# Earlier starts in the fused layer kernel: first Q/K reloads, expert block loads, expert matmuls and GELU, with their waits re-chosen, and the residual base sums moved later

A Trainium2 kernel in raw Bass, reviewed for correctness before it was run.

## The reference

~~~python
import numpy as np
import jax
import jax.numpy as jnp
def _softmax(x, axis=-1):
    return jax.nn.softmax(x, axis=axis)
def _gelu(x):
    return jax.nn.gelu(x, approximate=True)
def _silu(x):
    return jax.nn.silu(x)
def _sigmoid(x):
    return jax.nn.sigmoid(x)
def _layernorm(x, axis=-1, eps=1e-05):
    m = jnp.mean(x, axis=axis, keepdims=True)
    v = jnp.var(x, axis=axis, keepdims=True)
    return (x - m) / jnp.sqrt(v + eps)
def _scatter_add(tgt, idx, src, axis=0):
    return tgt.at[idx].add(src)
def _segment_sum(src, seg, n):
    return jax.ops.segment_sum(src, seg, n)
kernel_name = 'mk_seq_preln_d1_jaxref_r8_15c86d'
def setup_inputs(seed: int=0):
    np.random.seed(seed)
    _w = jnp.asarray
    def _L0_attn_setup():
        import jax, jax.numpy as jnp
        import numpy as np
        DIM = 128
        DIM_INNER = 192
        BATCH = 4
        SEQ = 512
        def log_g(x):
            return jnp.where(x >= 0, jnp.log(jax.nn.relu(x) + 0.5), -jax.nn.softplus(-x))
        def associative_scan_log(log_coeffs, log_values):
            a_star = jnp.cumsum(log_coeffs, axis=1)
            log_h0_plus_b = jax.lax.cumlogsumexp(log_values - a_star, axis=1)
            return a_star + log_h0_plus_b
        def _reference_tuple_inner(x, W_hg, b_hg, W_out, b_out, h0):
            seq_len = x.shape[1]
            hg = jnp.einsum('bsd,ed->bse', x, W_hg) + b_hg
            hidden, gate = jnp.split(hg, 2, axis=-1)
            log_coeffs = -jax.nn.softplus(gate)
            log_z = -jax.nn.softplus(-gate)
            log_values = log_z + log_g(hidden)
            prev_log_hidden = jnp.broadcast_to(log_g(h0)[None, None, :], (x.shape[0], 1, h0.shape[0]))
            log_values = jnp.concatenate([prev_log_hidden, log_values], axis=1)
            log_coeffs = jnp.pad(log_coeffs, ((0, 0), (1, 0), (0, 0)))
            log_out = associative_scan_log(log_coeffs, log_values)
            out = jnp.exp(log_out[:, -seq_len:])
            next_hidden = out[:, -1:]
            next_log_hidden = log_out[:, -1:]
            y = jnp.einsum('bsd,ed->bse', out, W_out) + b_out
            return (y, next_hidden, next_log_hidden)
        key = jax.random.key(seed)
        ks = jax.random.split(key, 6)
        s_in = 1.0 / np.sqrt(DIM)
        s_out = 1.0 / np.sqrt(DIM_INNER)
        return {'x': jax.random.normal(ks[0], (BATCH, SEQ, DIM), jnp.float32), 'W_hg': jax.random.normal(ks[1], (2 * DIM_INNER, DIM), jnp.float32) * s_in, 'b_hg': jnp.zeros((2 * DIM_INNER,), jnp.float32), 'W_out': jax.random.normal(ks[2], (DIM, DIM_INNER), jnp.float32) * s_out, 'b_out': jnp.zeros((DIM,), jnp.float32), 'h0': jax.random.normal(ks[3], (DIM_INNER,), jnp.float32)}
    _L0_attn_in = _L0_attn_setup()
    def _L0_ffn_setup():
        import jax, jax.numpy as jnp
        import numpy as np
        B, S, D, H, E, F, K = (2, 128, 128, 16, 8, 512, 2)
        EPS = 1e-05
        def _layernorm(x, g, b):
            mu = jnp.mean(x, axis=-1, keepdims=True)
            var = jnp.mean(jnp.square(x - mu), axis=-1, keepdims=True)
            return (x - mu) * jax.lax.rsqrt(var + EPS) * g + b
        key = jax.random.key(seed)
        ks = jax.random.split(key, 12)
        w = lambda k, shape: jax.random.normal(k, shape, dtype=jnp.float32) * 0.02
        return {'x': jax.random.normal(ks[0], (B, S, D), dtype=jnp.float32), 'ln1_g': jnp.ones((D,), jnp.float32), 'ln1_b': jnp.zeros((D,), jnp.float32), 'ln2_g': jnp.ones((D,), jnp.float32), 'ln2_b': jnp.zeros((D,), jnp.float32), 'Wq': w(ks[1], (D, D)), 'Wk': w(ks[2], (D, D)), 'Wv': w(ks[3], (D, D)), 'Wo': w(ks[4], (D, D)), 'Wg': w(ks[5], (D, E)), 'W1': w(ks[6], (E, D, F)), 'b1': jnp.zeros((E, F), jnp.float32), 'W2': w(ks[7], (E, F, D)), 'b2': jnp.zeros((E, D), jnp.float32)}
    _L0_ffn_in = _L0_ffn_setup()
    _d = {'L0_attn_x': _L0_attn_in['x'], 'L0_attn_W_hg': _L0_attn_in['W_hg'], 'L0_attn_b_hg': _L0_attn_in['b_hg'], 'L0_attn_W_out': _L0_attn_in['W_out'], 'L0_attn_b_out': _L0_attn_in['b_out'], 'L0_attn_h0': _L0_attn_in['h0'], 'L0_ffn_ln1_g': _L0_ffn_in['ln1_g'], 'L0_ffn_ln1_b': _L0_ffn_in['ln1_b'], 'L0_ffn_ln2_g': _L0_ffn_in['ln2_g'], 'L0_ffn_ln2_b': _L0_ffn_in['ln2_b'], 'L0_ffn_Wq': _L0_ffn_in['Wq'], 'L0_ffn_Wk': _L0_ffn_in['Wk'], 'L0_ffn_Wv': _L0_ffn_in['Wv'], 'L0_ffn_Wo': _L0_ffn_in['Wo'], 'L0_ffn_Wg': _L0_ffn_in['Wg'], 'L0_ffn_W1': _L0_ffn_in['W1'], 'L0_ffn_b1': _L0_ffn_in['b1'], 'L0_ffn_W2': _L0_ffn_in['W2'], 'L0_ffn_b2': _L0_ffn_in['b2']}
    _x0 = _d['L0_attn_x']
    _d['L0_attn_x'] = jax.random.normal(jax.random.fold_in(jax.random.key(seed), 1), (32, 256, 128), dtype=_x0.dtype)
    del _x0
    return _d
def reference(L0_attn_x, L0_attn_W_hg, L0_attn_b_hg, L0_attn_W_out, L0_attn_b_out, L0_attn_h0, L0_ffn_ln1_g, L0_ffn_ln1_b, L0_ffn_ln2_g, L0_ffn_ln2_b, L0_ffn_Wq, L0_ffn_Wk, L0_ffn_Wv, L0_ffn_Wo, L0_ffn_Wg, L0_ffn_W1, L0_ffn_b1, L0_ffn_W2, L0_ffn_b2):
    def _L0_attn_ref(x, W_hg, b_hg, W_out, b_out, h0):
        import jax, jax.numpy as jnp
        import numpy as np
        DIM = 128
        DIM_INNER = 192
        BATCH = 4
        SEQ = 512
        def log_g(x):
            return jnp.where(x >= 0, jnp.log(jax.nn.relu(x) + 0.5), -jax.nn.softplus(-x))
        def associative_scan_log(log_coeffs, log_values):
            a_star = jnp.cumsum(log_coeffs, axis=1)
            log_h0_plus_b = jax.lax.cumlogsumexp(log_values - a_star, axis=1)
            return a_star + log_h0_plus_b
        def _reference_tuple_inner(x, W_hg, b_hg, W_out, b_out, h0):
            seq_len = x.shape[1]
            hg = jnp.einsum('bsd,ed->bse', x, W_hg) + b_hg
            hidden, gate = jnp.split(hg, 2, axis=-1)
            log_coeffs = -jax.nn.softplus(gate)
            log_z = -jax.nn.softplus(-gate)
            log_values = log_z + log_g(hidden)
            prev_log_hidden = jnp.broadcast_to(log_g(h0)[None, None, :], (x.shape[0], 1, h0.shape[0]))
            log_values = jnp.concatenate([prev_log_hidden, log_values], axis=1)
            log_coeffs = jnp.pad(log_coeffs, ((0, 0), (1, 0), (0, 0)))
            log_out = associative_scan_log(log_coeffs, log_values)
            out = jnp.exp(log_out[:, -seq_len:])
            next_hidden = out[:, -1:]
            next_log_hidden = log_out[:, -1:]
            y = jnp.einsum('bsd,ed->bse', out, W_out) + b_out
            return (y, next_hidden, next_log_hidden)
        return _reference_tuple_inner(x, W_hg, b_hg, W_out, b_out, h0)[0]
    def _L0_ffn_ref(x, ln1_g, ln1_b, ln2_g, ln2_b, Wq, Wk, Wv, Wo, Wg, W1, b1, W2, b2):
        import jax, jax.numpy as jnp
        import numpy as np
        B, S, D, H, E, F, K = (2, 128, 128, 16, 8, 512, 2)
        EPS = 1e-05
        def _layernorm(x, g, b):
            mu = jnp.mean(x, axis=-1, keepdims=True)
            var = jnp.mean(jnp.square(x - mu), axis=-1, keepdims=True)
            return (x - mu) * jax.lax.rsqrt(var + EPS) * g + b
        Bb, Ss, Dd = x.shape
        Dh = Dd // H
        h = _layernorm(x, ln1_g, ln1_b)
        q = (h @ Wq).reshape(Bb, Ss, H, Dh)
        k = (h @ Wk).reshape(Bb, Ss, H, Dh)
        v = (h @ Wv).reshape(Bb, Ss, H, Dh)
        scores = jnp.einsum('bqhd,bkhd->bhqk', q, k) / jnp.sqrt(jnp.float32(Dh))
        attn = jax.nn.softmax(scores, axis=-1)
        ctx = jnp.einsum('bhqk,bkhd->bqhd', attn, v).reshape(Bb, Ss, Dd)
        x = x + ctx @ Wo
        m = _layernorm(x, ln2_g, ln2_b)
        xt = m.reshape(-1, Dd)
        T = xt.shape[0]
        probs = jax.nn.softmax(xt @ Wg, axis=-1)
        wts, idx = jax.lax.top_k(probs, K)
        wts = wts / jnp.sum(wts, axis=-1, keepdims=True)
        h1 = jax.nn.gelu(jnp.einsum('td,edf->etf', xt, W1) + b1[:, None, :])
        ye = jnp.einsum('etf,efd->etd', h1, W2) + b2[:, None, :]
        sel = ye[idx, jnp.arange(T)[:, None], :]
        moe_out = jnp.sum(wts[..., None] * sel, axis=1).reshape(Bb, Ss, Dd)
        return x + moe_out
    x = L0_attn_x
    x = x + _L0_attn_ref(_layernorm(x, axis=-1), L0_attn_W_hg, L0_attn_b_hg, L0_attn_W_out, L0_attn_b_out, L0_attn_h0)
    x = x + _L0_ffn_ref(_layernorm(x, axis=-1), L0_ffn_ln1_g, L0_ffn_ln1_b, L0_ffn_ln2_g, L0_ffn_ln2_b, L0_ffn_Wq, L0_ffn_Wk, L0_ffn_Wv, L0_ffn_Wo, L0_ffn_Wg, L0_ffn_W1, L0_ffn_b1, L0_ffn_W2, L0_ffn_b2)
    return x
_drawn_inputs = setup_inputs
def setup_inputs(seed=0):
    import zlib
    import numpy as np
    out = dict(_drawn_inputs(seed))
    spreads = {'L0_attn_b_hg': (0.0, 0.1),
     'L0_attn_b_out': (0.0, 0.1),
     'L0_ffn_ln1_g': (1.0, 0.6),
     'L0_ffn_ln1_b': (0.0, 0.8),
     'L0_ffn_ln2_g': (1.0, 0.6),
     'L0_ffn_ln2_b': (0.0, 0.8),
     'L0_ffn_b1': (0.0, 0.8),
     'L0_ffn_b2': (0.0, 0.28)}
    factors = {'L0_attn_h0': 3.165,
     'L0_ffn_Wq': 8.0,
     'L0_ffn_Wk': 8.0,
     'L0_ffn_Wv': 3.4,
     'L0_ffn_Wo': 3.972,
     'L0_ffn_W1': 3.478,
     'L0_ffn_W2': 3.185}
    for name, (base, spread) in spreads.items():
        noise = np.random.default_rng([zlib.crc32(name.encode()), seed]).standard_normal(out[name].shape)
        drawn = base * np.exp(spread * noise) if base else spread * noise
        out[name] = jnp.asarray(drawn.astype(out[name].dtype))
    for name, factor in factors.items():
        out[name] = (out[name] * factor).astype(out[name].dtype)
    return out
~~~

## The kernel before

This version passed the check below.

Parts that the change does not touch are left out, as marked.

~~~python
from contextlib import ExitStack
import numpy as np
import concourse.bass as bass
from concourse import mybir
ALU = mybir.AluOpType
ACT = mybir.ActivationFunctionType
AX = mybir.AxisListType
F32 = mybir.dt.float32
F16 = mybir.dt.float16
I32 = mybir.dt.int32
U32 = mybir.dt.uint32
P = 128
D = 128
NB, SL = 32, 256
T = NB * SL
NT = T // P
NG = NT // 4
NO = NT // 8
DI = 192
HC = DI // 2
HK = 64
NCH = DI // HK
H, DH = 16, 8
NE, F = 8, 512
FC = F // P
BS = 256
SEQ0 = [0, NB // 2, NB]
TILE0 = [q * SL // P for q in SEQ0]
GRP0 = [q // 2 for q in SEQ0]
OCT0 = [q // 4 for q in SEQ0]
BLK0 = [0]
for q0, q1 in zip(SEQ0, SEQ0[1:]):
    BLK0.append(BLK0[-1] + -(-(2 * (q1 - q0) * SL // BS + NE - 1) // 4) * 4)
NBLK = BLK0[-1]
HN, HBLK = TILE0[1], BLK0[1]
EPS = 1e-5
MUL = 32.0
BIG = 3.0e38
C_ID = 0
C_TRI = C_ID + P
C_KEY = C_TRI + P
C_END = C_KEY + NE
def constants():
# ... lines 44 to 46 left out
    c[:, C_KEY:C_KEY + NE] = NE - np.arange(NE)
    blocks = np.arange(NBLK, dtype=np.float32)[None]
    edge = np.zeros((4, 4, 2, SL), np.float16)
    edge[:, :, 1, :] = MUL
    return c, edge.reshape(4, -1), blocks
def layer_kernel(nc, x, w_hg, b_hg, w_out, b_out, h0, g1, be1, g2, be2, wq, wk, wv, wo, wg, w1, b1,
                 w2, b2, const, const_sel, const_blk, out):
    x_tok = x.rearrange("b (m p) d -> p (b m) d", p=P)
    out_tok = out.rearrange("b (m p) d -> p (b m) d", p=P)
    xs = nc.dram_tensor("expert_in", (NBLK * BS, 2 * D), F16, kind="Internal").ap()
    ys = nc.dram_tensor("expert_out", (NBLK * BS, D), F32, kind="Internal").ap()
    hl_dram = nc.dram_tensor("qk_parts", (NB, P, 4, SL), F16, kind="Internal").ap()
    ctx = ExitStack()
    with ctx:
        def sb(name, shape, dt=F32):
            return ctx.enter_context(nc.sbuf_tensor(name, shape, dt))
        def sem(name):
            return ctx.enter_context(nc.semaphore(name))
        bank = [ctx.enter_context(nc.psum_tensor(f"bank{k}", [P, 512], F32)) for k in range(8)]
# ... lines 66 to 69 left out
        X = sb("X", [P, NT, D])
        HT = sb("HT", [P, T])
        HTS = HT[:, :].bitcast(F16).rearrange("p (c t) -> p c t", c=2)
        MH = HT[:, :].rearrange("p (n d) -> p n d", d=D)
        V32 = MH
        MHL = HT[:, :].bitcast(F16).rearrange("p (n d) -> p n d", d=2 * D)
        Z = sb("Z", [P, NT, D])
# ... lines 77 to 98 left out
        QK = [sb(f"QK{s}", [P, 4, 2, SL], F16) for s in range(4)]
        VA = [sb(f"VA{s}", [P, 16, 64]) for s in range(2)]
# ... lines 101 to 124 left out
        at[0] = 0
        hl = [view(2 * 4 * SL, F16).rearrange("p (b c t) -> p b c t", b=2, c=4) for _ in range(2)]
        htg = [view(2 * 512, F16).rearrange("p (c t) -> p c t", c=2) for _ in range(2)]
        at[0] = 0
        PT = [view(512) for _ in range(8)]
        CT = view(512).rearrange("p (a t) -> p a t", a=2)
# ... lines 131 to 133 left out
        CN = view(2 * D).rearrange("p (t d) -> p t d", t=2)
        CNT = view(SL)
# ... lines 136 to 140 left out
        MT = view(512)
        lgs = [view(HN * NE) for _ in range(2)]
        key, oh1, oh2, l2, cum = (view(HN * NE) for _ in range(5))
        by_token = [view(HN) for _ in range(9)]
        w_2, dif = by_token[5:7]
        tot, off, nblk, endb = (view(NE) for _ in range(4))
# ... lines 147 to 154 left out
        XT = [view(2 * BS, F16).rearrange("p (c t) -> p c t", c=2) for _ in range(4)]
        G32 = [view(FC * BS) for _ in range(2)]
        GH, GL = ([QK[s][:, 2 * k:2 * k + 2, :, :].rearrange("p a b t -> p (a b t)") for s in range(4)]
                  for k in range(2))
        YB = [view(2 * D).rearrange("p (h d) -> p h d", h=2) for _ in range(2)]
# ... lines 160 to 170 left out
        b2_ready = sem("b2_ready")
        x_in = [sem(f"x_in{k}") for k in range(NO)]
        dve_own = sem("dve_own")
        pool_own = sem("pool_own")
# ... lines 175 to 213 left out
        qkv_done = sem("qkv_done")
        hi_ready = sem("hi_ready")
        lo_ready = sem("lo_ready")
        v3_ready = sem("v3_ready")
        hl_out = [sem(f"hl_out{k}") for k in range(2)]
        qk_in = [sem(f"qk_in{k}") for k in range(4)]
        va_ready = sem("va_ready")
# ... lines 221 to 245 left out
        lg_read = sem("lg_read")
        cnt_read = sem("cnt_read")
        xh5a = sem("xh5a")
        xh5d = sem("xh5d")
# ... lines 250 to 252 left out
        base_ready = sem("base_ready")
        lg_done = sem("lg_done")
        tot_ready = sem("tot_ready")
        cnt_sum = sem("cnt_sum")
        dif_ready = sem("dif_ready")
        exp6 = sem("exp6")
        idx_ready = sem("idx_ready")
        tab_ready = sem("tab_ready")
        route_done = sem("route_done")
        scattered = [sem(f"scattered{k}") for k in range(2)]
# ... lines 263 to 281 left out
        NPAR = 24
        ROUTE0 = SEQ0[1] + 4
        LAST = NO - 1
# ... lines 285 to 289 left out
        LEAD = 26
# ... lines 291 to 296 left out
        def used(eng, sem_, n):
            if not isinstance(n, int) or n >= 1:
                eng.wait_ge(sem_, n)
        def blocks(eng, first, body, second_part=None):
            for b in range(first, 4):
                body(b, b % 4)
            cut = HBLK // 4 - 2
            for r0, r1 in ((1, cut), (cut, NBLK // 4 - 2)) if second_part else ((1, NBLK // 4 - 2),):
                if second_part and r0 == cut:
                    second_part()
                with eng.Fori(r0, r1) as r:
                    for q in range(4):
# ... lines 309 to 315 left out
        def _(sp):
# ... lines 317 to 335 left out
            sp.wait_ge(preset, 2)
            for r in range(4):
                sp.dma_start(bo32[32 * r:32 * r + 1, :], b_out).then_inc(bout_in, 16)
            load_x(6)
            load_x(7)
            for h in range(2):
                par(wout[64 * h:64 * h + 64, :, :], w_out.rearrange("(c r) d -> r c d", r=HK))
                per_channel(h, bhg, b_hg)
                per_channel(h, h0s[:, :].rearrange("p (a c) -> p a c", a=1), h0)
            for k, src in enumerate((g1, be1, g2, be2)):
                par(aff[:, k:k + 1], src)
            par(wos[:, :], wo)
            par(wgs[:, :], wg)
            more(blkn[:, :], const_blk)
            more(b1s[:, :], b1)
            for r in (0, 32):
                more(b2in[r:r + 1, :, :], b2.rearrange("(a e) d -> a e d", a=1))
            sp.wait_ge(x_in[NO - 1], 16)
            sp.wait_ge(zero_ready, 1)
            rows = NBLK * BS // P
            xz = xs.rearrange("(p r) d -> p (r d)", r=rows)
            for k in range(rows * D // 512):
                sp.dma_start(xz[:, 1024 * k:1024 * k + 1024], zero.bitcast(F16)).then_inc(rows_clear, 16)
            sp.wait_ge(qk_zero, 4)
            for s in range(4):
                sp.dma_start(QK[s][31::32, :, :, :].rearrange("j g c t -> j (g c t)"), const_sel).then_inc(edge_in, 16)
            for i in range(NG):
                sp.wait_ge(hi_ready, i + 1)
                sp.wait_ge(lo_ready, i + 1)
                sp.dma_start(hl_dram[2 * i:2 * i + 2].rearrange("b p c t -> p b (c t)"),
                             hl[i % 2].rearrange("p b c t -> p b (c t)")).then_inc(hl_out[i % 2], 16)
            def load_qk(n):
                k = n // 2
                sp.wait_ge(hl_out[k % 2], 16 * (k // 2 + 1))
                if n >= 4:
                    sp.wait_ge(st_done, 16 * (n - 4) + 16)
                else:
                    sp.wait_ge(edge_in, 64)
                for r, (q, k) in enumerate(((0, 2), (1, 2), (0, 3))):
                    sp.dma_start(QK[n % 4][r::4, :, :, :], hl_dram[n, :, q:k + 1:k - q, :]
                                 .rearrange("(m g) c t -> m g c t", g=4)).then_inc(qk_in[n % 4], 16)
            def load_max(n):
                sp.wait_ge(nmt_ready, n + 1)
                sp.dma_start(QK[n % 4][31::32, :, 0, :], nmt[n % 2])\
                  .then_inc(nmt_in[n % 4], 16)
            for n in range(3):
                load_qk(n)
            def load_weight(k):
                if k >= 2:
                    sp.wait_ge(wsplit, 2 * (k - 1))
                e = k % NE
                if k < NE:
                    sp.dma_start(wst[k % 2][:, :], w1[e]).then_inc(wst_in[k % 2], 16)
                else:
                    sp.dma_start(wst[k % 2][:, :].rearrange("p (c f) -> p c f", c=FC),
                                 w2[e].rearrange("(c f) d -> f c d", f=P)).then_inc(wst_in[k % 2], 16)
            load_max(0)
            for n in range(1, NB):
                if n + 2 < NB:
                    load_qk(n + 2)
                load_max(n)
                if n < 2 * NE:
                    load_weight(n - 1)
                if n == 2 * NE - 1:
                    load_weight(n)
            def store_block(b, s):
                sp.wait_ge(yb_ready, b + 1)
                sp.dma_start(ys[bass.ds(b * BS, BS), :].rearrange("(h p) d -> p h d", p=P), YB[s])\
                  .then_inc(yb_out[s], 16)
            def load_block(b, q):
                sp.dma_start_transpose(XT[q], xs[bass.ds(b * BS, BS), :]).then_inc(xt_in[q], 16)
            def blocks_io(b, q):
                if exists(b + 7):
                    sp.wait_ge(up_done, b + 4)
                    load_block(b + 7, (q + 3) % 4)
                store_block(b, q % 2)
            sp.wait_ge(tab_ready, 2)
            sp.wait_ge(scattered[0], 32 * HN)
            for b in range(7):
                if b >= 4:
                    sp.wait_ge(up_done, b - 3)
                load_block(b, b % 4)
            blocks(sp, 0, blocks_io, second_part=lambda: sp.wait_ge(scattered[1], 32 * (NT - HN)))
            for i in range(NG):
                sp.wait_ge(comb, i + 1)
                sp.dma_start(out_tok[:, 4 * i:4 * i + 4, :], ob[i % 2]).then_inc(o_out[i % 2], 16)
            for s in range(2):
                sp.wait_ge(o_out[s], 16 * NG // 2)
        @block.gpsimd
        def _(pool):
            nc.gpsimd.memset(mhalf[:, :, :], -0.5).then_inc(preset, 1)
            def power(j, ready, done, n):
                pool.wait_ge(ready, j + 1)
                nc.gpsimd.tensor_tensor(rr[j % 2][:, 0:n, :], vv[j % 2][:, 0:n, :], mhalf[:, 0:n, :], ALU.pow)\
                    .then_inc(done, 1)
            def scaled(dst, src, j, n, t):
                return nc.gpsimd.tensor_scalar(dst, src, rr[j % 2][:, n, t:t + 1], nmr[j % 2][:, n, t:t + 1],
                                               ALU.mult, ALU.add)
            def power1(j):
                if j >= 2:
                    pool.wait_ge(xh1a, j - 1)
                    pool.wait_ge(xh1p, j - 1)
                power(j, norm1, rs1, 1)
# ... lines 439 to 459 left out
            power1(0)
            for j in range(NO):
                if j + 1 < NO:
                    power1(j + 1)
                normed1(j)
# ... lines 465 to 513 left out
            power3(0)
            for j in range(NO):
                normed3(2 * j)
                normed3(2 * j + 1)
                if j + 1 < NO:
                    power3(j + 1)
            def expand(b):
# ... lines 521 to 558 left out
            def moments5(j):
                T_, S_ = nc.gpsimd.tensor_tensor, nc.gpsimd.tensor_scalar
# ... lines 561 to 590 left out
            def lo5(j):
                pool.wait_ge(hi5_ready, j + 1)
                nc.gpsimd.tensor_tensor(octet(MHL, j)[:, :, D:2 * D], xh[j % 2][:, :, :], octet(MHL, j)[:, :, 0:D],
                                        ALU.subtract).then_inc(mh_ready, 1)
            def base(j):
                nc.gpsimd.tensor_tensor(octet(X, j), octet(X, j), octet(Z, j), ALU.add).then_inc(base_ready, 1)
            def scatter(n, k):
                pool.indirect_dma_start(xs, bass.IndirectOffsetOnAxis(idx[:, k, n:n + 1], 0),
                                        MHL[:, n, :], None).then_inc(scattered[n // HN], 16)
            def scatter_step(i):
                first = 16 * (ROUTE0 + 2) + 4
                return first + i * (16 * NB - 4 - first) // (2 * HN)
            sent = [0]
            def scatter_due(before):
                i = sent[0]
                if i < 2 * HN and scatter_step(i) < before:
                    if i == 0:
                        pool.wait_ge(mh_ready, OCT0[1])
                        pool.wait_ge(idx_ready, 1)
                    pool.wait_ge(st_done, scatter_step(i) + 1)
                    scatter(i // 2, i % 2)
                    sent[0] += 1
                    return True
                return False
            for b in range(2, NB + 1):
                if b < NB:
                    expand(b)
                if b - 2 < 2 * NE:
                    split_weight(b - 2)
                j, phase = divmod(b - 6, 4)
                due = 16 * b + 5
                if 0 <= j < LAST and phase == 0:
                    moments5(j)
                    scatter_due(due)
                    normed5(j, 0)
                    scatter_due(due)
                    normed5(j, 1)
                if 0 <= j < LAST and phase == 1:
                    hi5(j)
                    scatter_due(due)
                    lo5(j)
                if 0 <= j < OCT0[1] and phase == 2:
                    base(j)
                while scatter_due(due):
                    pass
            pool.wait_ge(norm_last, 1)
            nc.gpsimd.tensor_tensor(rr[1][:, 0, :], vv[1][:, 0, :], mhalf[:, 0, :], ALU.pow).then_inc(rs_last, 1)
            lo5(LAST)
            for j in range(OCT0[1], NO):
                base(j)
            pool.wait_ge(mh_ready, NO)
            pool.wait_ge(idx_ready, 2)
            for n in range(HN, NT):
                for k in range(2):
                    ahead = 2 * (n - HN) + k - 8
                    if ahead >= 0:
                        pool.wait_ge(down_done, ahead * (HBLK - 10) // (2 * (NT - HN) - 8) + 1)
                    scatter(n, k)
            pool.wait_ge(base_ready, NO)
            pool.wait_ge(scattered[0], 32 * HN)
            pool.wait_ge(scattered[1], 32 * (NT - HN))
            for part in range(2):
                for s in range(2):
                    pool.wait_ge(yb_out[s], 8 * BLK0[part + 1])
                for n in range(TILE0[part], TILE0[part + 1]):
                    done = gat_in[1 + (n - HN) // 4 if part else 0]
                    for k in range(2):
                        if part == 0:
                            pool.wait_ge(down_done, HBLK + (2 * n + k) * (HBLK - 2) // (2 * HN) + 1)
                        pool.indirect_dma_start(gat[k][:, n, :], None, ys[0:BS * BLK0[part + 1], :],
                                                bass.IndirectOffsetOnAxis(idx[:, k, n:n + 1], 0))\
                            .then_inc(done, 16)
        @block.scalar
        def _(act):
            def copy(dst, src):
                return nc.scalar.activation(dst, src, ACT.Copy)
            def normed1(j):
                act.wait_ge(nmr1, j + 1)
                if j >= 2:
                    act.wait_ge(tp1, j - 1)
                for t in range(4):
                    last = nc.scalar.activation(xh[j % 2][:, t, :], X[:, 8 * j + t, :], ACT.Identity,
                                                bias=nmr[j % 2][:, 0, t:t + 1], scale=rr[j % 2][:, 0, t:t + 1])
                last.then_inc(xh1a, 1)
            def hi1(j):
# ... lines 676 to 680 left out
            for s in range(2, 4):
# ... lines 682 to 684 left out
                last.then_inc(qk_zero, 1)
            for j in range(NO):
                normed1(j)
                if j >= 1:
                    hi1(j - 1)
            hi1(NO - 1)
            act.wait_ge(b3_done, 1)
            copy(bqkv[:, :], bank[3][:, 0:3]).then_inc(b3_ready, 1)
            act.wait_ge(bias_ready, 1)
            nc.scalar.activation(h0g[:, :], h0s[:, :], ACT.Sigmoid).then_inc(h0_sig, 1)
            def gates(u):
                s, c, k = u % 3, u % NCH, u % 2
                H_, G_ = bank[2 * k][:, :], bank[2 * k + 1][:, :]
# ... lines 698 to 703 left out
                nc.scalar.activation(ag[s], G_, ACT.Sigmoid, bias=bh2[:, 1, c:c + 1], scale=-1.0).then_inc(sig_g, 1)
            for u in range(NCH * NO):
                gates(u)
            def zed(i):
# ... lines 708 to 719 left out
            def parts3(i):
                s = i % 2
                act.wait_ge(qkv_done, i + 1)
                if i >= 2:
                    act.wait_ge(hl_out[s], 16 * (i // 2))
                for c in range(2):
                    last = nc.scalar.activation(hl[s][:, :, 2 * c, :],
                                                bank[3 * s + c][:, :].rearrange("p (b t) -> p b t", b=2),
                                                ACT.Identity, bias=bqkv[:, c:c + 1])
                last.then_inc(hi_ready, 1)
                copy(V32[:, 4 * i:4 * i + 4, :], bank[3 * s + 2][:, :].rearrange("p (n d) -> p n d", d=D))\
                    .then_inc(v3_ready, 1)
            for i in range(NG + 1):
                if i < NG:
                    zed(i)
                    hi3(i)
# ... lines 736 to 757 left out
            def mt_evac(k):
                act.wait_ge(tp5, k + 1)
                if k:
                    act.wait_ge(lg_done, k)
                nc.scalar.activation(MT, bank[6][:, :], ACT.Identity, bias=aff[:, 3:4], scale=aff[:, 2:3])\
                    .then_inc(mt_ready, 1)
# ... lines 764 to 771 left out
                        exp_step(16 * b + c)
                    if c == 0 and group_at(b - 7) is not None:
                        mt_evac(group_at(b - 7))
                    if c == 2 and b == ROUTE0 + 1:
                        exp_gate(0)
                    if b > 0 and c == 3:
                        ctx_evac(b - 1)
                    if b + 1 < NB and c == 8:
                        max_evac(b + 1)
                    if b > 0 and c == 10:
                        cnt_evac(b - 1)
            act.wait_ge(nmr5, 1)
            act.wait_ge(tp5, 2 * LAST - 2)
            act.wait_ge(mh_ready, LAST - 1)
            for t in range(4):
                last = nc.scalar.activation(xh[LAST % 2][:, t, :], Z[:, 8 * LAST + t, :], ACT.Identity,
                                            bias=nmr[1][:, 0, t:t + 1], scale=rr[1][:, 0, t:t + 1])
            last.then_inc(xh5a, 1)
            for g in range(2):
                act.wait_ge(tp5, 2 * LAST + g + 1)
                nc.scalar.activation(MT_last[g], bank[g][:, :], ACT.Identity, bias=aff[:, 3:4], scale=aff[:, 2:3])\
                    .then_inc(mt_ready, 1)
            act.wait_ge(xh5a, 1)
            act.wait_ge(xh5d, 1)
            copy(octet(MHL, LAST)[:, :, 0:D], xh[LAST % 2][:, :, :]).then_inc(hi5_ready, 1)
            exp_gate(1)
            act.wait_ge(tab_ready, 2)
            def gelu(b, s):
                e = act.value_load(blke[0:1, bass.ds(b, 1)], min_val=0, max_val=NE - 1)
                act.wait_ge(up_done, b + 1)
                used(act, gl_ready, b - 1)
                for c in range(FC):
                    last = nc.scalar.activation(G32[s][:, BS * c:BS * c + BS],
                                                bank[2 + 2 * s + c // 2][:, BS * (c % 2):BS * (c % 2) + BS],
                                                ACT.Gelu_apprx_tanh, bias=b1s[:, bass.ds(e * FC + c, 1)])
                last.then_inc(gelu_done, 1)
            def experts(b, q):
                if exists(b + 2):
                    gelu(b + 2, q % 2)
            blocks(act, -2, experts)
        @block.vector
        def _(dve):
            V = nc.vector
            count = [0]
            def own(ins):
                ins.then_inc(dve_own, 1)
                count[0] += 1
            def settled():
                dve.wait_ge(dve_own, count[0])
            def stats(j, buf):
                for t in range(8):
                    last = V.bn_stats(mom[:, t, :], buf[:, 8 * j + t, :])
                own(last)
                settled()
            def moments(j, done, second=False):
                s = j % 2
                V.tensor_tensor(ssum[:, :], mom[:, :, 1], mom[:, :, 4], ALU.add)
                V.tensor_tensor(sdif[:, :], mom[:, :, 1], mom[:, :, 4], ALU.subtract)
                own(V.tensor_tensor(sm2[:, :], mom[:, :, 2], mom[:, :, 5], ALU.add))
                settled()
                V.tensor_scalar(mean[s][:, :], ssum[:, :], 0.5, None, ALU.mult)
                own(V.scalar_tensor_tensor(sq[:, :], sdif[:, :], D / 4.0, sdif[:, :], ALU.mult, ALU.mult))
                settled()
                own(V.tensor_tensor(sq[:, :], sm2[:, :], sq[:, :], ALU.add))
                settled()
                if second:
# ... lines 838 to 858 left out
            moments1(1)
            for j in range(NO):
                offsets(j, rs1, nmr1)
                if j >= 2:
                    lo1(j - 2)
                if j + 2 < NO:
                    moments1(j + 2)
                if j == NO - 2:
                    dve.wait_ge(params_in, 16 * NPAR)
                    V.tensor_scalar(bh2[:, 0, :], bhg[:, 0, :], 0.5, None, ALU.add)
                    V.tensor_scalar(bh2[:, 1, :], bhg[:, 1, :], -1.0, None, ALU.mult).then_inc(bias_ready, 1)
            lo1(NO - 2)
            lo1(NO - 1)
            dve.wait_ge(h0_sig, 1)
            dve.wait_ge(bias_ready, 1)
# ... lines 874 to 900 left out
            values(0)
            for u in range(NCH * NO):
                product(u)
                if u + 1 < NCH * NO:
                    values(u + 1)
                scans(u)
                if u % NCH == 2 and u > NCH:
                    add_y(u // NCH - 1)
            add_y(NO - 1)
            def lo3(i):
                dve.wait_ge(ht_hi, i + 1)
                V.scalar_tensor_tensor(htg[i % 2][:, 1, :], htg[i % 2][:, 0, :], -1.0, bank[6 + i % 2][:, :],
                                       ALU.mult, ALU.add).then_inc(ht_lo, 1)
            def parts3(i):
                s = i % 2
                dve.wait_ge(hi_ready, i + 1)
                for c in range(2):
                    last = V.scalar_tensor_tensor(hl[s][:, :, 2 * c + 1, :],
                                                  bank[3 * s + c][:, :].rearrange("p (b t) -> p b t", b=2),
                                                  bqkv[:, c:c + 1], hl[s][:, :, 2 * c, :], ALU.add, ALU.subtract)
                last.then_inc(lo_ready, 1)
            def moments3(j):
                dve.wait_ge(x1_ready, 2 * j + 2)
                stats(j, X)
                moments(j, norm3, True)
            moments3(0)
            for j in range(NO):
                if j >= 2:
                    dve.wait_ge(z_pool, 2 * j - 2)
                offsets(j, rs3, nmr3, 2)
                if j >= 1:
                    lo3(2 * j - 1)
                if j + 1 < NO:
                    moments3(j + 1)
                if j >= 1:
                    parts3(2 * j - 2)
                lo3(2 * j)
                if j >= 1:
                    parts3(2 * j - 1)
            lo3(NG - 1)
            parts3(NG - 2)
            parts3(NG - 1)
            def max_chunk(u):
                n, g, j = u // 16, u // 4 % 4, u % 4
# ... lines 945 to 977 left out
            def read_logits(k):
                dve.wait_ge(lg_done, k + 1)
                part, g = divmod(k, 2 * OCT0[1])
                V.tensor_copy(lgs[part][:, 4 * NE * g:4 * NE * g + 4 * NE], bank[7][:, 288:288 + 4 * NE])\
                    .then_inc(lg_read, 1)
# ... lines 983 to 989 left out
            def route(part):
# ... lines 991 to 999 left out
                if not part:
                    dve.wait_ge(lg_read, 2 * OCT0[1])
                dve.wait_ge(ones_ready, 1)
                dve.wait_ge(more_in, 64)
# ... lines 1004 to 1027 left out
                dve.wait_ge(cnt_sum, part + 1)
                V.tensor_copy(cnts, sums).then_inc(cnt_read, 1)
                dve.wait_ge(cnt_read, part + 1)
                yield
                step(V.tensor_scalar(cntn[:, :], cnts[:, 0:NE], float(BS - 1), None, ALU.add))
# ... lines 1033 to 1061 left out
                yield
                V.tensor_scalar(blke[:, of_blocks], blkf[:, 0:nb], float(NE - 1), None, ALU.min).then_inc(tab_ready, 1)
                yield
                dve.wait_ge(exp6, part + 1)
# ... lines 1066 to 1069 left out
                V.tensor_tensor(wts[:, 1, of_tiles], w_2, wts[:, 0, of_tiles], ALU.mult).then_inc(route_done, 1)
                for done in (idx_ready, tab_ready, route_done):
                    dve.wait_ge(done, part + 1)
                yield
# ... lines 1074 to 1110 left out
            last.then_inc(xh5d, 1)
            dve.wait_ge(lg_done, 2 * NO)
            step(V.tensor_copy(lgs[1][:, NE * (HN - 8):NE * HN], bank[2][:, 0:8 * NE]))
            dve.wait_ge(lg_read, 2 * LAST)
            for _ in route(1):
# ... lines 1116 to 1122 left out
            def y_out(b, s):
                dve.wait_ge(down_done, b + 1)
                used(dve, yb_out[s], 8 * (b - s))
                V.tensor_reduce(YB[s], bank[6 + s][:, :].rearrange("p (h k d) -> p h d k", h=2, k=2), AX.X, ALU.add)                    .then_inc(yb_ready, 1)
            def experts(b, q):
                if exists(b - 1):
                    y_out(b - 1, (q + 1) % 2)
                if exists(b + 2):
                    split(b + 2, (q + 2) % 4)
            blocks(dve, -2, experts)
            y_out(NBLK - 1, 1)
            dve.wait_ge(base_ready, NO)
            for i in range(NG):
                if i < GRP0[1]:
                    dve.wait_ge(gat_in[0], 32 * HN)
                else:
                    dve.wait_ge(gat_in[1 + i - GRP0[1]], 32 * 4)
# ... lines 1140 to 1154 left out
        def _(pe):
# ... lines 1156 to 1161 left out
            pe.wait_ge(const_in, 16)
            for j in range(NO):
                pe.wait_ge(xh1a, j + 1)
                if j >= 2:
# ... lines 1166 to 1194 left out
            def y_step(j):
# ... lines 1196 to 1208 left out
                last.then_inc(y_done, 1)
            for u in range(NCH * NO):
                hidden_gate(u)
                if u % NCH == 1 and u > NCH:
                    y_step(u // NCH - 1)
            y_step(NO - 1)
            def tp3_step(i):
                pe.wait_ge(xh3, i + 1)
# ... lines 1217 to 1219 left out
            def qkv(i):
                s = i % 2
                pe.wait_ge(ht_lo, i + 1)
                if i >= 2:
                    pe.wait_ge(lo_ready, i - 1)
                    pe.wait_ge(v3_ready, i - 1)
                pairs = ((w3h, 0), (w3h, 1), (w3l, 0))
# ... lines 1227 to 1234 left out
            pe.wait_ge(w3_ready, 2)
            pe.wait_ge(x1_ready, NG)
            for i in range(NG + 1):
                if i < NG:
                    tp3_step(i)
                if i >= 1:
# ... lines 1241 to 1331 left out
            def logits(k, dst, mt):
                pe.wait_ge(mt_ready, k + 1)
                for t in range(4):
                    last = mm(dst[:, NE * t:NE * t + NE], mt[:, P * t:P * t + P], wgs[:, :])
                last.then_inc(lg_done, 1)
            def counts(part, dst):
                pe.wait_ge(tot_ready, part + 1)
                mm(dst[:, 0:NE], ones[:, 0:P], tot)
                mm(dst[:, NE:2 * NE], cst[:, C_TRI:C_TRI + P], tot).then_inc(cnt_sum, 1)
            pe.wait_ge(lo_ready, NG - 1)
            pe.wait_ge(v3_ready, NG - 1)
            for u in range(LEAD):
                scores(0, u, False, True)
                if u == 17:
                    max_t(0)
            pe.wait_ge(lo_ready, NG)
            pe.wait_ge(v3_ready, NG)
            for t in range(16 * NB + 16):
                b, c = t // 16, t % 16
# ... lines 1351 to 1363 left out
                if b > 0 and c == 5:
                    if group_at(b - 7) is not None:
                        pe.wait_ge(mt_ready, group_at(b - 7) + 1)
                    ctx_t(b - 1)
                if b + 1 < NB and c == 7:
                    if 2 <= b < 2 + NE:
                        pe.wait_ge(b1_added, b - 1)
                    if group_at(b - 7) is not None:
                        pe.wait_ge(lg_read, group_at(b - 7) + 1)
                    if b == ROUTE0 + 1:
                        pe.wait_ge(cnt_read, 1)
                    max_t(b + 1)
                if b > 0 and c == 9:
                    ctx_n(b - 1)
                if b > 0 and c == 12:
                    ctx_o(b - 1, b + 1 < NB)
                if c == 13 and group_at(b - 6) is not None:
                    tp5_group(group_at(b - 6))
            pe.wait_ge(x3_ready, NB)
            pe.wait_ge(xh5a, 1)
            transposes(bank[0], xh[LAST % 2], 0).then_inc(tp5, 1)
            pe.wait_ge(xh5d, 1)
            transposes(bank[1], xh[LAST % 2], 4).then_inc(tp5, 1)
            for g in range(2):
                logits(2 * LAST + g, bank[2][:, 4 * NE * g:4 * NE * g + 4 * NE], MT_last[g])
            counts(1, bank[4][:, 0:2 * NE])
            pe.wait_ge(tab_ready, 2)
            pe.wait_ge(wsplit, 4 * NE)
            pe.wait_ge(b2_ready, 1)
            def expert_of(b):
                return pe.value_load(blke[0:1, bass.ds(b, 1)], min_val=0, max_val=NE - 1)
            def up_part(w, e, c):
                return w[:, bass.ds(e, 1), P * c:P * c + P].rearrange("p a f -> p (a f)")
            def up(b, q, e):
                for c in range(FC):
                    dst = bank[2 + 2 * (q % 2) + c // 2][:, BS * (c % 2):BS * (c % 2) + BS]
                    mm(dst, up_part(w1h, e, c), XT[q][:, 0, :], stop=False)
                    yield
                    mm(dst, up_part(w1h, e, c), XT[q][:, 1, :], start=False, stop=False)
                    yield
                    last = mm(dst, up_part(w1l, e, c), XT[q][:, 0, :], start=False)
                    if c < FC - 1:
                        yield
                last.then_inc(up_done, 1)
                yield
            def down(b, q, e):
                for h in range(2):
                    dst = bank[6 + q % 2][:, 2 * P * h:2 * P * h + 2 * P]
                    for c in range(FC):
                        x = slice(BS * c + P * h, BS * c + P * h + P)
                        w = w2p[:, bass.ds(e, 1), c, :, :].rearrange("p a k d -> p (a k d)")
                        mm(dst, GH[q][:, x], w, start=c == 0, stop=False)
                        yield
# ... lines 1417 to 1426 left out
            carried = [pe.alloc_register(f"expert{k}") for k in range(4)]
            def experts(b, q):
                looped = not isinstance(b, int)
                u, qu = b + 3, (q + 3) % 4
                base = q if looped else b
                if looped and q == 0:
                    known.clear()
                    known.update((k, pe.snap(carried[k], min_val=0, max_val=NE - 1)) for k in range(4))
                if not looped and b == NBLK - 8:
                    known.clear()
                for x, k in ((u, base + 3), (b, base)):
                    if exists(x) and k not in known:
                        known[k] = expert_of(x)
                ups, downs = [], []
                if exists(u):
                    pe.wait_ge(xt_in[qu], 4 * (u - qu) + 16)
                    used(pe, gelu_done, u - 1)
                    ups = up(u, qu, known[base + 3])
                if exists(b):
                    pe.wait_ge(gl_ready, b + 1)
                    used(pe, yb_ready, b - 1)
                    downs = down(b, q, known[base])
                for turn in range(12):
                    for _ in zip(range(1), ups):
                        pass
                    for _ in zip(range(1 + turn % 2), downs):
                        pass
                    if turn == 4 and exists(b + 4):
                        known[base + 4] = expert_of(b + 4)
                    if turn == 8 and (looped and q == 3 or not looped and b == 3):
                        for k in range(4):
                            pe.reg_mov(carried[k], known[4 + k])
            blocks(pe, -3, experts)
def kernel(**inputs):
    import concourse.bacc as bacc
    from concourse.bass_utils import run_bass_kernel_spmd
    a = {k: np.asarray(v) for k, v in inputs.items()}
    const, const_sel, const_blk = constants()
    arrays = {
        "x": a["L0_attn_x"],
        "w_hg": a["L0_attn_W_hg"].T,
        "b_hg": a["L0_attn_b_hg"].reshape(4, HC).T,
        "w_out": a["L0_attn_W_out"].T,
        "b_out": a["L0_attn_b_out"].reshape(1, D),
        "h0": a["L0_attn_h0"].reshape(2, HC).T,
        "g1": a["L0_ffn_ln1_g"].reshape(D, 1),
        "be1": a["L0_ffn_ln1_b"].reshape(D, 1),
        "g2": a["L0_ffn_ln2_g"].reshape(D, 1),
        "be2": a["L0_ffn_ln2_b"].reshape(D, 1),
        "wq": a["L0_ffn_Wq"],
        "wk": a["L0_ffn_Wk"],
        "wv": a["L0_ffn_Wv"],
        "wo": a["L0_ffn_Wo"],
        "wg": a["L0_ffn_Wg"],
        "w1": a["L0_ffn_W1"],
        "b1": a["L0_ffn_b1"].reshape(NE, FC, P).transpose(2, 0, 1).reshape(P, NE * FC),
        "w2": a["L0_ffn_W2"],
        "b2": a["L0_ffn_b2"],
        "const": const,
# ... lines 1486 to 1490 left out
    args = [nc.dram_tensor(k, v.shape, mybir.dt.from_np(v.dtype), kind="ExternalInput").ap()
            for k, v in arrays.items()]
    args.append(nc.dram_tensor("out", (NB, SL, D), F32, kind="ExternalOutput").ap())
# ... lines 1494 to 1496 left out
~~~

## The change

The version shortens the transitions between phases. The first three Q/K reloads are issued inside the loop that stores the Q/K parts. The expert phase starts on the first half's block table while the vector engine is still routing the second half: the loads wait for the last logits, the tensor engine for the first table plus the count read-out, and both tensor and scalar engines wait for the second table only at the split of the block loop. The second half's residual sums move from in front of the second scatter into its middle.

~~~diff
--- before.py
+++ after.py
@@ -358,13 +358,8 @@
                 sp.dma_start(xz[:, 1024 * k:1024 * k + 1024], zero.bitcast(F16)).then_inc(rows_clear, 16)
             sp.wait_ge(qk_zero, 4)
             for s in range(4):
                 sp.dma_start(QK[s][31::32, :, :, :].rearrange("j g c t -> j (g c t)"), const_sel).then_inc(edge_in, 16)
-            for i in range(NG):
-                sp.wait_ge(hi_ready, i + 1)
-                sp.wait_ge(lo_ready, i + 1)
-                sp.dma_start(hl_dram[2 * i:2 * i + 2].rearrange("b p c t -> p b (c t)"),
-                             hl[i % 2].rearrange("p b c t -> p b (c t)")).then_inc(hl_out[i % 2], 16)
             def load_qk(n):
                 k = n // 2
                 sp.wait_ge(hl_out[k % 2], 16 * (k // 2 + 1))
                 if n >= 4:
@@ -373,14 +368,19 @@
                     sp.wait_ge(edge_in, 64)
                 for r, (q, k) in enumerate(((0, 2), (1, 2), (0, 3))):
                     sp.dma_start(QK[n % 4][r::4, :, :, :], hl_dram[n, :, q:k + 1:k - q, :]
                                  .rearrange("(m g) c t -> m g c t", g=4)).then_inc(qk_in[n % 4], 16)
+            for i in range(NG):
+                sp.wait_ge(hi_ready, i + 1)
+                sp.wait_ge(lo_ready, i + 1)
+                sp.dma_start(hl_dram[2 * i:2 * i + 2].rearrange("b p c t -> p b (c t)"),
+                             hl[i % 2].rearrange("p b c t -> p b (c t)")).then_inc(hl_out[i % 2], 16)
+                if 3 <= i < 6:
+                    load_qk(i - 3)
             def load_max(n):
                 sp.wait_ge(nmt_ready, n + 1)
                 sp.dma_start(QK[n % 4][31::32, :, 0, :], nmt[n % 2])\
                   .then_inc(nmt_in[n % 4], 16)
-            for n in range(3):
-                load_qk(n)
             def load_weight(k):
                 if k >= 2:
                     sp.wait_ge(wsplit, 2 * (k - 1))
                 e = k % NE
@@ -408,9 +408,9 @@
                 if exists(b + 7):
                     sp.wait_ge(up_done, b + 4)
                     load_block(b + 7, (q + 3) % 4)
                 store_block(b, q % 2)
-            sp.wait_ge(tab_ready, 2)
+            sp.wait_ge(lg_done, 2 * NO)
             sp.wait_ge(scattered[0], 32 * HN)
             for b in range(7):
                 if b >= 4:
                     sp.wait_ge(up_done, b - 3)
@@ -635,18 +635,18 @@
                     pass
             pool.wait_ge(norm_last, 1)
             nc.gpsimd.tensor_tensor(rr[1][:, 0, :], vv[1][:, 0, :], mhalf[:, 0, :], ALU.pow).then_inc(rs_last, 1)
             lo5(LAST)
-            for j in range(OCT0[1], NO):
-                base(j)
             pool.wait_ge(mh_ready, NO)
             pool.wait_ge(idx_ready, 2)
             for n in range(HN, NT):
                 for k in range(2):
                     ahead = 2 * (n - HN) + k - 8
                     if ahead >= 0:
                         pool.wait_ge(down_done, ahead * (HBLK - 10) // (2 * (NT - HN) - 8) + 1)
                     scatter(n, k)
+                if (n - HN) % 4 == 3 and 8 <= n - HN < 24:
+                    base(OCT0[1] + (n - HN - 8) // 4)
             pool.wait_ge(base_ready, NO)
             pool.wait_ge(scattered[0], 32 * HN)
             pool.wait_ge(scattered[1], 32 * (NT - HN))
             for part in range(2):
@@ -794,9 +794,9 @@
             act.wait_ge(xh5a, 1)
             act.wait_ge(xh5d, 1)
             copy(octet(MHL, LAST)[:, :, 0:D], xh[LAST % 2][:, :, :]).then_inc(hi5_ready, 1)
             exp_gate(1)
-            act.wait_ge(tab_ready, 2)
+            act.wait_ge(tab_ready, 1)
             def gelu(b, s):
                 e = act.value_load(blke[0:1, bass.ds(b, 1)], min_val=0, max_val=NE - 1)
                 act.wait_ge(up_done, b + 1)
                 used(act, gl_ready, b - 1)
@@ -807,9 +807,9 @@
                 last.then_inc(gelu_done, 1)
             def experts(b, q):
                 if exists(b + 2):
                     gelu(b + 2, q % 2)
-            blocks(act, -2, experts)
+            blocks(act, -2, experts, second_part=lambda: act.wait_ge(tab_ready, 2))
         @block.vector
         def _(dve):
             V = nc.vector
             count = [0]
@@ -1386,9 +1386,10 @@
             transposes(bank[1], xh[LAST % 2], 4).then_inc(tp5, 1)
             for g in range(2):
                 logits(2 * LAST + g, bank[2][:, 4 * NE * g:4 * NE * g + 4 * NE], MT_last[g])
             counts(1, bank[4][:, 0:2 * NE])
-            pe.wait_ge(tab_ready, 2)
+            pe.wait_ge(tab_ready, 1)
+            pe.wait_ge(cnt_read, 2)
             pe.wait_ge(wsplit, 4 * NE)
             pe.wait_ge(b2_ready, 1)
             def expert_of(b):
                 return pe.value_load(blke[0:1, bass.ds(b, 1)], min_val=0, max_val=NE - 1)
@@ -1455,9 +1456,9 @@
                         known[base + 4] = expert_of(b + 4)
                     if turn == 8 and (looped and q == 3 or not looped and b == 3):
                         for k in range(4):
                             pe.reg_mov(carried[k], known[4 + k])
-            blocks(pe, -3, experts)
+            blocks(pe, -3, experts, second_part=lambda: pe.wait_ge(tab_ready, 2))
 def kernel(**inputs):
     import concourse.bacc as bacc
     from concourse.bass_utils import run_bass_kernel_spmd
     a = {k: np.asarray(v) for k, v in inputs.items()}
~~~

## The check

The check is the build for the chip, then a run in the instruction-level simulator with its race detector on. The run must end, and the outputs must be finite and agree with the reference within bounds. The ways it can end:

A. it passes
B. a data race: two accesses to the same memory (SBUF, PSUM or DRAM) that nothing orders, a PSUM bank conflict among them
C. a semaphore race: a wait that different increments can meet, or an increment or clear that is not ordered with a wait and can change what the wait sees
D. deadlock or hang: instructions wait on each other for ever, whether the build finds the cycle, the simulator stops, or the run times out
E. NaN or inf turns up in an output or on the way
F. wrong values: finite, but they differ from the reference by more than the check allows
G. a read of memory that was never written or still holds another tile's data, or an access out of bounds
H. the build refuses the kernel: no space, an operand or instruction that the hardware rules do not allow, or a check of the builder such as low-precision accumulation
I. the chip stops the program with an error

## The review, before the run

Sizes: NG=16, NO=8, HN=32, HBLK=40, NBLK=80, so `cut` = 8. The two loops cover b=4..31 and b=32..71, and the tail covers 72..79.

**XT and G32 against older users of the scratch (least trusted, since part of the `view` layout is left out).** SP now fills XT after `sp.wait_ge(lg_done, 2 * NO)` instead of after `tab_ready` 2, so XT writes can overlap `route(1)`.
- Logits 14 and 15 are the PE's last reads of `MT_last`. PT, CT, CN and CNT were consumed earlier in PE order, and 16 increments of `lg_done` exist.
- `route(1)` still uses lgs, key, oh1, cum and the rest. `route(0)` uses the same working buffers while attention is live, so they cannot share bytes with PT or CT.
- XT, G32 and YB need 1024+2048+512 = 3584 words. PT alone is 4096, so a restart at offset 0 stays inside attention storage.
- `by_token` was already live after `tab_ready` 2 in the passing version, so XT and G32 did not cover it.
- G32 writes follow `up_done`, and therefore the PE's `cnt_read` wait.

**PSUM.** up(0) takes banks 2 and 3; up(1) takes 4 and 5. Bank 2 held the last logits and bank 4 the counts. DVE copies bank 2 before `route(1)`, then reads the counts with `V.tensor_copy(cnts, sums).then_inc(cnt_read, 1)`. The new `pe.wait_ge(cnt_read, 2)` covers both reads, and one increment per part gives exactly 2. Part 0 already reuses its count bank after `cnt_read` 1. Down banks 6 and 7 wait for `gl_ready`, which DVE raises after routing. The Trainium skill's "PSUM — Partial Sum Buffer" requires separation by bank and quadrant, and these waits give it.

**blke.** Before the split the PE reads at most entry 31+4 = 35 and ACT at most 31+2 = 33, both below 40. `tab_ready` 1 covers 0..39. Both engines wait for 2 before b=32. DVE writes 40..79 meanwhile, at disjoint addresses.

**Expert registers over two loops.** At q=3 of r=7, `carried` receives `known[4..7]`, the experts of blocks 32..35. The second loop clears `known` at q=0 and snaps `carried` again. The tail clears at b=72. Safe.

**xs.** SP still waits for `scattered[0]` at 32*32 = 1024 before any load. The first loop loads at most block 38. Part 1 waits for `scattered[1]`, as before.

**Early Q/K reloads.** load_qk(0), (1) and (2) run after stores 3, 4 and 5.
- They wait for `hl_out[0]`, `hl_out[0]` and `hl_out[1]` at 16. Store 2 cannot be issued until ACT has seen `hl_out[0]` at 16, and store 3 likewise for `hl_out[1]`. The first 16 counts therefore belong to stores 0 and 1, which avoids the shared-semaphore trap in the Trainium skill's "DMA: Bandwidth & Descriptors".
- Later stores write `hl_dram` rows 6 and up, while the reads touch rows 0..2.
- `edge_in` 64 orders the zeroing and edge rows. Those rows must survive until attention, so QK is not scratch in between.
- `load_qk` is defined before the loop, and load_qk(3) onwards is unchanged.

**base.** The condition holds at n-HN = 11, 15, 19 and 23, giving octets 4, 5, 6 and 7. With the four earlier ones, `base_ready` reaches 8. The gathers and the combine both wait for NO. The calls only move later on Pool, so no ordering into them is lost.

**Deadlock.** `route(1)` needs the counts, issued before the new PE waits, and `exp6`, issued by `exp_gate(1)` before any GELU. PE down(0) and gelu(2) wait for DVE splits, which follow routing. Pool's largest `down_done` target in the scatter is 55*30//56+1 = 30, reachable from part 0. No cycle.

**Other inputs.** `wsplit` 32 and `b2_ready` are still awaited. `more_in` is awaited in `route(0)`, and `b1_added` by the PE during attention, so `b1s` is ready for GELU.

**Numerics.** Only the issue order changes; no arithmetic does.

A 79, B 9, C 2, D 3, E 1, F 3, G 1, H 2, I 0.

Forecast: A.

## The result

The version failed with a data race.

~~~text
RaceCondition: Single-core race (core 0)
WRITE(arena) without proper synchronization with prior op READ(arena) that updates hl_out0 to 128, but this WRITE only waited on hl_out0 >= 112. The prior op is SDMA packets on HWDGE queue of SP (qSPDynamicHW) engines 0,1,2,3,4,5,6,7,8,9,10,11,12,13,14,15 (#112 on engine 0).
Prior Instruction I-204 :  SP DMACopy wait:S[lo_ready]>=15 out=[dt.float16@qk_parts_set+3670016:[[1024, 128], [131072, 2], [1, 1024]]] in=[dt.float16@arena_set:[[17280, 128], [1024, 2], [1, 1024]]] queue=qSPDynamicHW mode=Copy oob_is_err=True cce_op=AluOpType.bypass single_packet=False ant_dge_precooked=True  update:S[hl_out0]+=16
Current Instruction I-2815 : ACT Activation wait:S[st_done]>=1 out=[dt.float32@arena_set:[[8640, 128], [1, 512]]] in=[dt.float32@bank3_set:[[512, 128], [1, 512]], 0, 0.3535533905932738, 0] func=ActivationFunctionType.Exp  update:S[exp_done]++1
~~~

## The repair

A later version passed the same check. Against the failing version:

~~~diff
--- before.py
+++ after.py
@@ -759,18 +759,20 @@
                 act.wait_ge(tp5, k + 1)
                 if k:
                     act.wait_ge(lg_done, k)
                 nc.scalar.activation(MT, bank[6][:, :], ACT.Identity, bias=aff[:, 3:4], scale=aff[:, 2:3])\
                     .then_inc(mt_ready, 1)
             def exp_gate(part):
                 act.wait_ge(dif_ready, part + 1)
                 n = TILE0[part + 1] - TILE0[part]
                 nc.scalar.activation(w_2[:, 0:n], dif[:, 0:n], ACT.Exp).then_inc(exp6, 1)
+            for s in range(2):
+                act.wait_ge(hl_out[s], 16 * NG // 2)
             max_evac(0)
             for b in range(NB + 1):
                 for c in range(16):
                     if b < NB:
                         exp_step(16 * b + c)
                     if c == 0 and group_at(b - 7) is not None:
                         mt_evac(group_at(b - 7))
                     if c == 2 and b == ROUTE0 + 1:
                         exp_gate(0)
~~~

## Why

The two accesses in the message are both in the shared scratch arena. The code sets `at[0] = 0`, carves `hl` first, then sets `at[0] = 0` again and carves `PT`.

One `hl` slot is `view(2 * 4 * SL, F16)`, which is 2048 half words or 1024 fp32 words. One PT tile is 512 words. `hl[0]` therefore shares its bytes with PT[0] and PT[1], and `hl[1]` with PT[2] and PT[3]. In the message, the read and the write both start at offset 0 of `arena_set`.

The prior instruction is the store of trip i=14:
- It waits for `lo_ready` at 15, which is i + 1.
- Its DRAM offset 3670016 is 28 × 131072, which is row 2i of `hl_dram`.
- It reads `hl[0]`, and as the eighth even store it brings `hl_out[0]` to 128.

The current instruction is an Exp that waits for `st_done` at 1 and writes words 0..511. That is the first score tile going into PT.

ACT's own last wait on that semaphore is in `parts3(14)`: `act.wait_ge(hl_out[s], 16 * (i // 2))` gives 112. That count proves stores 0 to 12 of slot 0, not store 14. The printed PE waits for `lo_ready` and `v3_ready` at NG order the producers and other consumers of that phase. They do not order SP's DMA, which may still be reading `hl`.

The old version had no explicit wait for 128 before the Exp either. The likely reason it passed is queue order. `for n in range(3): load_qk(n)` stood after the whole store loop, so the loads of sequence 0 came behind stores 14 and 15 on SP's queue. Each load covers 32 partitions, which by the Trainium skill's "DMA: Bandwidth & Descriptors" uses all 16 engines. That page also says that when a later descriptor of one engine's queue completes, an earlier one has finished reading. Completion of those loads, passed through PE to `st_done`, thus also covered the reads of `hl`.

The change issued loads 0, 1 and 2 after stores 3, 4 and 5. Their completion no longer says anything about stores 14 and 15.

`load_max(0)` still follows the stores, but its destination has four partitions. By the same page it uses at most four engines, so it could cover at most those.

The repair adds, on ACT before `max_evac(0)` and the first `exp_step`:

`for s in range(2): act.wait_ge(hl_out[s], 16 * NG // 2)`

The target is 128 for each slot, the full count of eight stores. It covers store 14 in `hl[0]` and store 15 in `hl[1]`, so the second overlap is closed as well. This is a cure: the overwriting engine waits for full completion of the last readers. No line of the repair does anything else. The early loads and every other part of the change stay, and the later version passed.

The evidence leaves some things open. The PE waits on `qk_in` and `nmt_in` are in lines left out, so the chain that protected the old version is inferred from its pass and from the queue rules. The output printed holds one report, so the pair store 15 and PT[2] or PT[3] was not seen.

## On a chip

The code lets the Exp write PT[0] while store 14 may still be reading `hl[0]`, which could corrupt the Q/K parts of sequence 28 in `hl_dram` (PT[1] lies over those of sequence 29). The same DMA page says nothing orders DMAs across the 16 engines, so a later DMA on at most four of them, such as `load_max(0)`, does not vouch for the whole store, and the hazard is real. No chip run is shown, and the store may in practice finish well before the first Exp.

## The review in hindsight

The review forecast A and gave B 9. The step that went wrong is the list under "Early Q/K reloads". It checks the load's semaphore, the DRAM rows ("Later stores write `hl_dram` rows 6 and up, while the reads touch rows 0..2") and the QK rows. It treats a moved DMA as having only its own operands to protect. It assumed without checking that nothing else relied on the loads coming after the last store.

The printed code showed the missing question. `hl` and `PT` both begin at `at[0] = 0`, and a search for `hl_out` shows ACT waiting for no more than 16 * 7 = 112 while eight stores per slot make 128. With the loads moved, no printed line on ACT, DVE or PE waits for stores 14 and 15 before the Exp.

The review did suspect the scratch overlays, naming them "least trusted", and it counted PT at 4096 words. It applied that to XT, G32, YB and the routing buffers, and not to the earlier handover from `hl` to `PT`. Its checks of the PSUM banks, `blke`, `base` and the expert registers are consistent with the later pass, which kept those changes.

## What to carry to other kernels

When a DMA moves earlier in its queue, list what its completion used to prove about the DMAs formerly ahead of it, not only whether its own operands are ready. For every scratch buffer whose bytes get a new tenant, find what on the new writer's path shows the last reader complete, such as a wait that reaches the full count of its semaphore. A producer's slot-reuse wait stops short of the last trips, here at 112 of 128. If only queue order covers the rest, add the explicit wait before reordering.
